# A change to a kernel

A Trainium2 kernel in raw Bass. Each change is traced through the code before it is run; then its result is given, and at the end why.

## The inputs

From the reference program:

~~~python
kernel_name = 'mk_adaln_attn_ffn_d2_seqx_r4_374d90'
~~~

The reference program's inputs, by name, type and shape:

~~~text
x: float32 [4, 512, 512]
fside_BxSxS_0: float32 [4, 512, 512]
cond_512: float32 [4, 128]
L0_cond_w: float32 [512]
L0_cond_u: float32 [512]
L0_attn_in_proj_w: float32 [2368, 512]
L0_attn_conv_w: float32 [1280, 4]
L0_attn_dt_bias: float32 [64]
L0_attn_A_log: float32 [64]
L0_attn_D: float32 [64]
L0_attn_norm_w: float32 [1024]
L0_attn_out_proj_w: float32 [512, 1024]
L0_cond2_w: float32 [512]
L0_cond2_u: float32 [512]
L0_ffn_w1: float32 [2048, 512]
L0_ffn_w2: float32 [512, 2048]
L1_cond_w: float32 [512]
L1_cond_u: float32 [512]
L1_attn_Wq: float32 [512, 2048]
L1_attn_Wk: float32 [512, 512]
L1_attn_Wv: float32 [512, 512]
L1_attn_Wo: float32 [2048, 512]
L1_cond2_w: float32 [512]
L1_cond2_u: float32 [512]
L1_ffn_W: float32 [512, 512]
L1_ffn_ln_w: float32 [512]
L1_ffn_ln_b: float32 [512]
~~~

## The kernel

This version passes the check below. Parts that the changes do not touch are left out, as marked.

~~~python
from contextlib import ExitStack
import numpy as np
import concourse.bass as bass
from concourse import mybir
F32 = mybir.dt.float32
BF16 = mybir.dt.bfloat16
ALU = mybir.AluOpType
ACT = mybir.ActivationFunctionType
AX = mybir.AxisListType
P = 128
B, S, C = 4, 512, 512
CT = C // P
TT = S // P
HID, STATE, HEADS, CONV, CHUNK = 1024, 128, 64, 4, 64
# ... lines 15 to 19 left out
QH, KVH, HD = 32, 8, 64
QT = QH * HD // P
# ... lines 22 to 24 left out
def apart(eng, k):
    eng.sem_inc(k.apart[eng.engine], 1)
# ... lines 27 to 35 left out
class Cond:
    def __init__(self, nc, work, cin, xs, setup, which, mid=None):
        self.nc, self.setup, self.which, self.cin, self.xs = nc, setup, which, cin, xs
        self.mid = cin if mid is None else mid
        self.slots = r = work.shape[1] // 6
        self.f, self.ek, self.e, self.ekv, self.nb, self.db = (work[:, r * i:r * i + r, :] for i in range(6))
        self.ve, self.df, self.nf = self.f, self.ek, self.ekv
        self.past = B * (which - setup.first)
        (self.x_landed, self.clamped, self.exps, self.products, self.scanned, self.sums, self.den_ready, self.inverse,
# ... lines 45 to 47 left out
    def sync(self, sp, b, f_dram):
        n = b + self.past
        for j in range(CT):
            if j >= self.slots:
                sp.wait_ge(self.sums, n * 8 + 2 * (j - self.slots + 1))
                apart(sp, self.setup)
# ... lines 54 to 57 left out
        self.nc.scalar.preload_act_table_set(EXP_LN)
    def scalar(self, act, b, pairs=False):
        nc, n = self.nc, b + self.past
        def exps(j):
            q = j % self.slots
            act.wait_ge(self.clamped, n * 8 + 2 * j + 2)
            nc.scalar.activation(self.ek[:, q, :], self.ek[:, q, :], ACT.Exp).then_inc(self.exps, 1)
            yield
            nc.scalar.activation(self.e[:, q, :], self.e[:, q, :], ACT.Exp).then_inc(self.exps, 1)
            yield
        def inverse(j):
            q = j % self.slots
            act.wait_ge(self.den_ready, n * 4 + j + 1)
            nc.scalar.activation(self.df[:, q, :], self.df[:, q, :], ACT.Ln).then_inc(self.ln_done, 1)
            yield
            act.wait_ge(self.ln_done, n * 4 + j + 1)
            nc.scalar.activation(self.df[:, q, :], self.df[:, q, :], ACT.Exp, scale=-1.0).then_inc(self.inverse, 1)
            yield
        if pairs:
            for j in range(0, CT, 2):
                yield from exps(j)
                yield from exps(j + 1)
                yield from inverse(j)
                yield from inverse(j + 1)
            return
        lag = self.slots - 1
        for j in range(CT + lag):
            if j < CT:
                yield from exps(j)
            if j >= lag:
                yield from inverse(j - lag)
    def gpsimd(self, pool, b, pairs=False):
        nc, n = self.nc, b + self.past
        def products(j):
            q = j % self.slots
            pool.wait_ge(self.exps, n * 8 + 2 * j + 2)
            pool.wait_ge(self.f_landed[j % 2], n * 32 + 16 * (j // 2) + 16)
            nc.gpsimd.tensor_tensor(self.ekv[:, q, :], self.ek[:, q, :], self.f[:, q, :], ALU.mult).then_inc(self.products, 1)
            yield
            nc.gpsimd.tensor_tensor(self.e[:, q, :], self.e[:, q, :], self.ek[:, q, :], ALU.subtract).then_inc(self.products, 1)
            yield
            pool.wait_ge(self.products, n * 12 + 3 * j + 2)
            nc.gpsimd.tensor_tensor(self.ve[:, q, :], self.e[:, q, :], self.f[:, q, :], ALU.mult).then_inc(self.products, 1)
            yield
        def sums(j):
            q = j % self.slots
            pool.wait_ge(self.scanned, n * 16 + 4 * j + 1)
            nc.gpsimd.tensor_tensor(self.db[:, q, :], self.db[:, q, :], self.e[:, q, :], ALU.add).then_inc(self.sums, 1)
            yield
            pool.wait_ge(self.scanned, n * 16 + 4 * j + 2)
            nc.gpsimd.tensor_tensor(self.nb[:, q, :], self.nb[:, q, :], self.ve[:, q, :], ALU.add).then_inc(self.sums, 1)
            yield
        if pairs:
            for j in range(0, CT, 2):
                yield from products(j)
                yield from products(j + 1)
                yield from sums(j)
                yield from sums(j + 1)
            return
        lag = self.slots - 1
        for j in range(CT + lag):
            if j < CT:
                yield from products(j)
            if j >= lag:
                yield from sums(j - lag)
    def gate_vector(self, v, b, tiles=range(CT)):
        n = b + self.past
        for j in tiles:
            v.wait_ge(self.sigmoid, n + 1)
            v.wait_ge(self.quotient, n * 4 + j + 1)
            self.nc.vector.tensor_tensor(self.cin[:, j, :], self.mid[:, j, :], self.xs[:, j, :], ALU.mult).then_inc(self.ready, 1)
    def vector(self, v, b, pairs=False):
        nc, setup, w, n = self.nc, self.setup, self.which, b + self.past
        one = bass.ds(b, 1) if not isinstance(b, int) else slice(b, b + 1)
        def clamp(j):
            q = j % self.slots
            v.wait_ge(self.f_landed[j % 2], n * 32 + 16 * (j // 2) + 16)
            if j >= self.slots:
                v.wait_ge(self.sums, n * 8 + 2 * (j - self.slots) + 2)
                v.wait_ge(self.quotient, n * 4 + j - self.slots + 1)
            nc.vector.tensor_scalar(self.ek[:, q, :], self.f[:, q, :], 30.0, None, ALU.min).then_inc(self.clamped, 1)
            nc.vector.tensor_scalar(self.e[:, q, :], self.f[:, q, :], setup.u[:, w, j:j + 1], 30.0, ALU.add, ALU.min).then_inc(self.clamped, 1)
        def finish(j):
            q = j % self.slots
            v.wait_ge(self.inverse, n * 4 + j + 1)
            nc.vector.scalar_tensor_tensor(out=self.mid[:, j, :], in0=self.nf[:, q, :], scalar=setup.gain[:, one],
                                           in1=self.df[:, q, :], op0=ALU.mult, op1=ALU.mult).then_inc(self.quotient, 1)
            yield
        def clamp_(j):
            clamp(j)
            yield
        def scan(j, out, x, back):
            q = j % self.slots
            decay = setup.decay[:, w, j, one].broadcast_to([P, S])
            way = slice(None, None, -1) if back else slice(None)
            nc.vector.tensor_tensor_scan(out[:, q, way], decay, x[:, q, way], 0.0, ALU.mult, ALU.add).then_inc(self.scanned, 1)
        def sums(j):
            q = j % self.slots
            v.wait_ge(self.sums, n * 8 + 2 * j + 2)
            v.wait_ge(self.scanned, n * 16 + 4 * j + 4)
            nc.vector.tensor_tensor(self.df[:, q, :], self.df[:, q, :], self.db[:, q, :], ALU.add).then_inc(self.order, 1)
            yield
            nc.vector.tensor_tensor(self.nf[:, q, :], self.nf[:, q, :], self.nb[:, q, :], ALU.add).then_inc(self.order, 1)
            v.wait_ge(self.order, n * 8 + 2 * j + 2)
            nc.vector.tensor_scalar(self.df[:, q, :], self.df[:, q, :], 1e-8, None, ALU.max).then_inc(self.den_ready, 1)
            yield
        def scans(j):
# ... lines 165 to 173 stand in the diff
            v.wait_ge(self.scanned, n * 16 + 4 * j + 2)
            scan(j, self.nf, self.ekv, False)
            yield
        def middle(j):
            yield from scans(j)
            yield from sums(j)
        if pairs:
            for j in range(0, CT, 2):
                for step in (clamp_, scans, sums, finish):
                    yield from step(j)
                    yield from step(j + 1)
        elif self.slots == 1:
            for j in range(CT):
                clamp(j)
                yield
                yield from middle(j)
                yield from finish(j)
        else:
            for j in range(CT + 2):
                if j >= 2:
                    yield from finish(j - 2)
                if j < CT:
                    clamp(j)
                    yield
                if 1 <= j <= CT:
                    yield from middle(j - 1)
def whole(part):
    for _ in part:
        pass
def some(part, count):
    for _ in range(count):
        next(part, None)
def passes(eng, body):
    body(0, True)
    with eng.Fori(1, B - 1) as b:
        body(b, True)
    body(B - 1, False)
class Consts:
    pass
def setup_phase(nc, ctx, a):
    k = Consts()
    k.apart = {e.engine: ctx.enter_context(nc.semaphore(f"apart_{n}"))
               for n, e in (("sync", nc.sync), ("tensor", nc.tensor), ("gpsimd", nc.gpsimd))}
    k.cond_sems = [ctx.enter_context(nc.semaphore(f"cond_{n}")) for n in (
        "x_landed clamped exps products scanned sums den_ready inverse sigmoid ready order quotient ln_done f_landed0 f_landed1").split()]
    k.ident = ctx.enter_context(nc.sbuf_tensor("ident", [P, P], F32))
    k.identb = ctx.enter_context(nc.sbuf_tensor("identb", [P, P], BF16))
# ... lines 221 to 266 left out
def mamba_phase(nc, a, k, x_in, x_out):
    with ExitStack() as c:
        def sb(n, shape, dt=F32):
            return c.enter_context(nc.sbuf_tensor("m_" + n, shape, dt))
        def sem(n):
            return c.enter_context(nc.semaphore("m_" + n))
        win = sb("win", [P, CT, 2 * HID + 2 * STATE + HEADS])
        wout = sb("wout", [P, HT, C])
        convw = sb("convw", [P, 10, CONV])
        dvec = sb("dvec", [P, HT])
        normw = sb("normw", [P, HT])
        dtb = sb("dtb", [HEADS, 2])
        aneg = sb("aneg", [HEADS, 1])
        reset = sb("reset", [HEADS, S])
        expand = sb("expand", [P, HT, P])
        sel = sb("sel", [P, HEADS], BF16)
        selmask = sb("selmask", [P, HEADS, CHUNK], BF16)
        ind = sb("ind", [3 * NCH, TT, P], BF16)
        i64 = sb("i64", [HEADS, HEADS])
        cin = sb("cin", [P, CT, S])
        xc = sb("xc", [P, 10, S])
        xeo = sb("xeo", [P, 2, 2, TT, P])
        y = sb("y", [P, HT, S])
        xdec = y[:, :, :].rearrange("p m (t e) -> p (m t) e", t=TT)
        btok = sb("btok", [P, TT, 2, STATE])
        rows = sb("rows", [3 * NCH, HEADS * CHUNK], BF16)
        work = sb("work", [P, 20, S])
        prev = work[:, 0:14, :].rearrange("p (n h) e -> p n (h e)", h=2)
        dt_v, dt_e, dt_u, dt_l, dt_t, dA, dAc, dd = (work[0:HEADS, i, :] for i in range(8))
        r1, r2 = work[0:HEADS, 8, :], work[0:HEADS, 9, :]
        dtd = work[:, 18, :]
        dtt = sb("dtt", [P, TT, P])
        eacc = sb("eacc", [P, S])
        parts = sb("parts", [HEADS, 3, S], BF16)
        neg12 = sb("neg12", [P, S], BF16)
        neg3i = sb("neg3i", [P, S], BF16)
        cdd = work[0:HEADS, 10, :].rearrange("p (n h) -> p n h", n=NCH)
        cd = work[:, 19, :].rearrange("p (n h) -> p n h", n=NCH)
        cd8 = sb("cd8", [HEADS, NCH])
        cbs = sb("cbs", [P, TT, CHUNK])
        xpad = sb("xpad", [P, 2, CONV - 1 + S])
        acc = sb("acc", [P, 2, S])
        lmat = sb("lmat", [P, 3, HPT, CHUNK])
        ex = sb("ex", [P, 2, S])
        t1 = sb("t1", [P, S])
        yt = sb("yt", [P, S])
        rinv = ex[:, 0, :]
        eps = sb("eps", [P, 1])
        xres = xpad[:, :, CONV - 1:]
        bank = [c.enter_context(nc.psum_tensor(f"m_bank{i}", [P, 512], F32)) for i in range(8)]
        scratch = a["scratch"]
# ... lines 318 to 324 stand in the diff
        pe_z = sem("pe_z")
        act_evac, act_silu, act_dt, act_exp, act_ex, act_sq, act_rinv, act_zs, act_w, act_neg = (
            sem("act_" + n) for n in "evac silu dt exp ex sq rinv zs w neg".split())
        dv_conv, dv_taps, dv_bt, dv_dtt, dv_xdec, dv_cb, dv_cd, dv_st, dv_xeo, dv_m, dv_y, dv_res, dv_order, dv_init = (
            sem("dv_" + n) for n in "conv taps bt dtt xdec cb cd st xeo m y res order init".split())
        dv_yorder, dv_parts, dv_cdsb, dv_restmp = (sem("dv_" + n) for n in "yorder parts cdsb restmp".split())
        pool_st, pool_res = sem("pool_st"), sem("pool_res")
        pool_init = sem("pool_init")
        scr_out, scr_in = sem("scr_out"), sem("scr_in")
        res_in = [sem("res_in0"), sem("res_in1")]
        stored = sem("stored")
        NORDER = 9
        block = c.enter_context(nc.Block())
        @block.sync
        def _(sp):
            cond0.sync_x(sp, 0, x_in)
            cond0.sync(sp, 0, a["fT"])
            for dst, src in ((dtb[:, :], a["dtb"]), (convw[:, :, :], a["convw"]), (reset[:, :], a["reset"]), (dvec[:, :], a["dvec"]),
                             (sel[:, :], a["sel"]), (i64[:, :], a["ident"][0:64, 0:64]), (neg3i[64:128, :], a["i64rep"]),
                             (normw[:, :], a["normw"]), (wout[:, :, :], a["woutT"]), (expand[:, :, :], a["expand"]),
                             (selmask[:, :, :], a["selmask"]), (ind[:, :, :], a["ind"])):
                sp.dma_start(dst, src).then_inc(weights, 16)
            def batch(b, ahead):
                sp.wait_ge(dv_parts, b * 7 + 5)
                apart(sp, k)
                sp.dma_start(scratch.rearrange("k h t -> h k t"), parts[:, :, :]).then_inc(scr_out, 16)
                sp.wait_ge(scr_out, b * 16 + 16)
                apart(sp, k)
                sp.wait_ge(pe_seg, b * 32)
                apart(sp, k)
                for i in range(3):
                    sp.dma_start(rows[i * NCH:(i + 1) * NCH, :].rearrange("c (h l) -> c h l", h=HEADS),
                                 scratch[i, :, :].rearrange("h (c l) -> c h l", c=NCH)).then_inc(scr_in, 16)
                if ahead:
                    sp.wait_ge(pe_z, b * HT + HT)
                    apart(sp, k)
                    sp.wait_ge(pool_st, b * 6 + 6)
                    apart(sp, k)
                    cond.sync(sp, b + 1, a["fT"])
                    sp.wait_ge(pe_yo, b * HT + HT)
                    apart(sp, k)
                    cond.sync_x(sp, b + 1, x_in)
                sp.wait_ge(dv_conv, b * 10 + 10)
                apart(sp, k)
                for o in range(CT):
                    if o >= 2:
                        sp.wait_ge(dv_res, b * CT + o - 1)
                        apart(sp, k)
                        sp.wait_ge(stored, b * 64 + 16 * (o - 1))
                        apart(sp, k)
                    sp.dma_start(xres[:, o % 2, :], x_in[b, o * P:(o + 1) * P, :]).then_inc(res_in[o % 2], 16)
                    if o >= 1:
                        sp.wait_ge(dv_res, b * CT + o)
                        apart(sp, k)
                        sp.dma_start(x_out[b, (o - 1) * P:o * P, :], xres[:, (o - 1) % 2, :]).then_inc(stored, 16)
                sp.wait_ge(dv_res, b * CT + CT)
                apart(sp, k)
                sp.dma_start(x_out[b, (CT - 1) * P:CT * P, :], xres[:, (CT - 1) % 2, :]).then_inc(stored, 16)
                sp.wait_ge(stored, b * 64 + 64)
                apart(sp, k)
            passes(sp, batch)
        @block.tensor
        def _(pe):
            pe.wait_ge(win_landed, 16)
            pe.wait_ge(pool_init, 3)
            def batch(b, ahead):
# ... lines 391 to 464 left out
                for m in range(HT):
# ... lines 466 to 484 left out
                    for t in range(TT):
                        n = m * TT + t
                        pe.wait_ge(dv_m, b * 32 + n + 1)
                        apart(pe, k)
                        for par in range(2):
                            for hp in range(4):
                                for q in range(2):
                                    mm = nc.tensor.matmul(
                                        bank[5 + q][32 * hp:32 * hp + 32, t * CHUNK:(t + 1) * CHUNK],
                                        xeo[64 * q:64 * q + 64, m % 2, par, t, 32 * hp:32 * hp + 32],
                                        lmat[64 * q:64 * q + 64, n % 3, 2 * hp + par, :], start=(par == 0), stop=(par == 1))
# ... lines 496 to 511 left out
        def _(act):
# ... lines 513 to 519 left out
            def batch(b, ahead):
# ... lines 521 to 524 left out
                def conv_in(i):
# ... lines 526 to 530 left out
                    else:
                        act.wait_ge(pe_ssq, b * HT)
                        act.wait_ge(stored, b * 64)
# ... lines 534 to 610 left out
        def _(v):
# ... lines 612 to 623 left out
            def batch(b, ahead):
# ... lines 625 to 693 left out
                for m in range(HT):
# ... lines 695 to 697 left out
                    for par in range(2):
                        nc.vector.tensor_tensor(
                            xeo[:, m % 2, par, :, :].rearrange("p t (hp r e) -> p t hp r e", r=2, e=HP)[:, :, :, par, :],
                            bank[4][:, :].rearrange("p (t hp r e) -> p t hp r e", t=TT, r=2, e=HP)[:, :, :, par, :],
                            dtt[:, :, HPT * m:HPT * m + HPT].rearrange("p t (hp r) -> p t hp r", r=2)[:, :, :, par].unsqueeze(3).broadcast_to([P, TT, 4, HP]),
                            ALU.mult).then_inc(dv_xeo, 1)
                    for t in range(TT):
# ... lines 705 to 708 left out
                        if n >= FIRST:
                            some(later, PIECES[(n - FIRST) % TILE] + (n > FIRST and (n - FIRST) % TILE == 0))
# ... lines 711 to 726 left out
                for o in range(CT):
# ... lines 728 to 730 left out
                    v.wait_ge(res_in[o % 2], b * 32 + 16 * (o // 2) + 16)
                    nc.vector.tensor_tensor(xres[:, o % 2, :], xres[:, o % 2, :], tmp, ALU.add).then_inc(dv_res, 1)
# ... lines 733 to 743 left out
def ffn0_phase(nc, a, k, x_in, x_out):
    with ExitStack() as c:
        def sb(n, shape, dt=F32):
            return c.enter_context(nc.sbuf_tensor("f_" + n, shape, dt))
        def sem(n):
            return c.enter_context(nc.semaphore("f_" + n))
# ... lines 750 to 754 left out
        work = sb("work", [P, 12, S])
# ... lines 756 to 766 left out
        xres = sb("xres", [P, CT, S])
# ... lines 768 to 771 left out
        cond = Cond(nc, work, cin, sb("xs", [P, CT, S]), k, 1, mid=sb("mid", [P, CT, S]))
        w_landed, res_in, stored = sem("w_landed"), sem("res_in"), sem("stored")
        pe_sum, pe_x, pe_xq, pe_m1, pe_hq, pe_m2, pe_o = (sem("pe_" + n) for n in "sum x xq m1 hq m2 o".split())
# ... lines 775 to 783 left out
        def _(sp):
            cond.sync_x(sp, 0, x_in)
# ... lines 786 to 788 left out
            def batch(b, ahead):
                if ahead:
                    sp.wait_ge(cond.ready, (b + cond.past) * CT + CT)
                    apart(sp, k)
                    cond.sync_x(sp, b + 1, x_in)
                    cond.sync(sp, b + 1, a["fT"])
                sp.dma_start(xres[:, :, :], x_in[b, :, :].rearrange("(j p) t -> p j t", p=P)).then_inc(res_in, 16)
                sp.wait_ge(dv_o, b * TT + TT)
                apart(sp, k)
                sp.dma_start(x_out[b, :, :].rearrange("(j p) t -> p j t", p=P), xres[:, :, :]).then_inc(stored, 16)
                sp.wait_ge(stored, b * 16 + 16)
                apart(sp, k)
            passes(sp, batch)
        @block.tensor
        def _(pe):
# ... lines 804 to 806 left out
            def batch(b, ahead):
# ... lines 808 to 846 left out
                def out(t):
# ... lines 848 to 851 left out
                    mm.then_inc(pe_o, 1)
# ... lines 853 to 864 left out
        def _(act):
            cond.gate_scalar(act, 0)
            whole(cond.scalar(act, 0))
            def batch(b, ahead):
# ... lines 869 to 886 left out
                def last(t):
                    act.wait_ge(pe_m2, b * TT + t + 1)
                    act.wait_ge(dv_scale[1], b * TT + t + 1)
                    if t >= 2:
                        act.wait_ge(pe_o, b * TT + t - 1)
# ... lines 892 to 924 left out
        def _(v):
# ... lines 926 to 938 left out
            def batch(b, ahead):
# ... lines 940 to 951 left out
                    link(nc.vector.reciprocal(s[6], s[5]))
                    link(nc.vector.tensor_scalar(s[7], s[6], 127.0, s[4], ALU.mult, ALU.mult))
                    nc.vector.tensor_scalar(s[8], s[5], wsc[:, 6 + i:7 + i], None, ALU.mult).then_inc(dv_scale[i], 1)
                    link(nc.vector.tensor_scalar(rounded, src, s[7], ROUND, ALU.mult, ALU.add))
                    link(nc.vector.tensor_scalar(rounded, rounded, ROUND + 127.0, ROUND - 128.0, ALU.min, ALU.max))
                    nc.vector.tensor_scalar(whole, rounded, ROUND, None, ALU.subtract).then_inc(done, 1)
                def first(t):
                    v.wait_ge(pe_x, b * TT + t + 1)
                    nc.vector.tensor_copy(xr[:, t % 2, :], x_ps[:, :]).then_inc(dv_xt, 1)
                    v.wait_ge(dv_xt, b * TT + t + 1)
                    quantize(t, 0, xr[:, t % 2, :], C, xr[:, t % 2, :], xqt[:, t % 2, :], dv_xq)
                def second(t):
                    q = t % 2
                    v.wait_ge(act_gelu, b * TT + t + 1)
                    quantize(t, 1, h[:, q, :], INNER, h[:, q, :], hqt[:, q, :], dv_hq)
                    for i in range(2):
                        v.wait_ge(pe_hq, b * 2 * TT + 2 * t + i + 1)
                        nc.vector.tensor_copy(hq[:, q, 8 * i:8 * i + 8, :].rearrange("p j e -> p (j e)"), hq_ps[i][:, :]).then_inc(dv_ht, 1)
                def last(t):
                    v.wait_ge(pe_o, b * TT + t + 1)
                    if t == 0:
                        v.wait_ge(res_in, b * 16 + 16)
                    nc.vector.tensor_tensor(xres[:, :, t * P:(t + 1) * P], xres[:, :, t * P:(t + 1) * P],
                                            o_ps[:, :].rearrange("p (j e) -> p j e", j=CT), ALU.add).then_inc(dv_o, 1)
                first(0)
                for t in range(TT):
                    if t + 1 < TT:
                        first(t + 1)
                    if t % 2 == 0:
                        some(later, 2 if t == 0 else 4)
                    else:
                        some(later, 8)
                    second(t)
                    if t % 2:
                        some(later, 4)
                    if t:
                        last(t - 1)
                last(TT - 1)
                link.close()
                whole(later)
                if ahead:
                    cond.gate_vector(v, b + 1)
            passes(v, batch)
def attn_phase(nc, a, k, x_in, x_out):
    with ExitStack() as c:
        def sb(n, shape, dt=F32):
            return c.enter_context(nc.sbuf_tensor("a_" + n, shape, dt))
        def sem(n):
            return c.enter_context(nc.semaphore("a_" + n))
        NP_ = 5
        LAG = 3
        NS = 2 * QT * TT
        wq, wk, wv, wo = sb("wq", [P, CT, QH * HD]), sb("wk", [P, CT, C]), sb("wv", [P, CT, C]), sb("wo", [P, QT, C])
        cos, sin = sb("cos", [P, S]), sb("sin", [P, S])
        causal = sb("causal", [P, P], BF16)
        cin = sb("cin", [P, CT, S])
        q = sb("q", [P, QT, S])
        keys = sb("keys", [P, KVH, S])
        values = sb("values", [P, TT, C])
        work = sb("work", [P, 8 + NP_, S])
        pt = [work[:, 0:4, :], work[:, 4:8, :]]
        probs = work[:, 8:8 + NP_, :]
        swapped = pt
        cwork = sb("cwork", [P, 6, S])
        kraw = cwork[:, 0:4, :]
        xs = sb("xs", [P, CT, S])
        nmax = sb("nmax", [P, 8])
        total = sb("total", [P, 8])
        xres = sb("xres", [P, CT, S])
        bank = [c.enter_context(nc.psum_tensor(f"a_bank{i}", [P, 512], F32)) for i in range(8)]
        cond = Cond(nc, cwork, cin, xs, k, 2)
        w_landed, res_in, stored = sem("w_landed"), sem("res_in"), sem("stored")
        big_landed = [sem(n + "_landed") for n in ("wk", "wv", "wq", "wo")]
        FIRST, TILE = 6, 29
        swap = [sem("swap0"), sem("swap1")]
        pe_qkv, pe_s, pe_t, pe_o, pe_out = (sem("pe_" + n) for n in "qkv s t o out".split())
        act_qkv, act_exp, act_o = (sem("act_" + n) for n in "qkv exp o".split())
        pool_rot, pool_p, pool_zero = (sem("pool_" + n) for n in "rot p zero".split())
        dv_cos, dv_rot, dv_k, dv_max, dv_inv, dv_pt, dv_res = (sem("dv_" + n) for n in "cos rot k max inv pt res".split())
        block = c.enter_context(nc.Block())
        @block.sync
        def _(sp):
            sp.dma_start(cos[:, :], a["cos"]).then_inc(w_landed, 16)
            sp.dma_start(sin[:, :], a["sin"]).then_inc(w_landed, 16)
            sp.dma_start(causal[:, :], a["causal"]).then_inc(w_landed, 16)
            cond.sync_x(sp, 0, x_in)
            cond.sync(sp, 0, a["fT"])
            def batch(b, ahead):
                for g in range(5):
                    sp.wait_ge(act_qkv, b * 24 + (4 if g == 0 else 8 + 4 * g))
                    apart(sp, k)
                    if g >= 2:
                        sp.wait_ge(dv_rot, b * QT + 4 * (g - 2))
                        apart(sp, k)
                        sp.wait_ge(dv_k, b * 8 + 8)
                        apart(sp, k)
                    src = kraw if g == 0 else q[:, 4 * g - 4:4 * g, :]
                    for i in range(4):
                        j = i ^ 1
                        sp.dma_start(swapped[g % 2][32 * i:32 * i + 32, :, :], src[32 * j:32 * j + 32, :, :]).then_inc(swap[g % 2], 16)
                sp.wait_ge(stored, b * 16)
                apart(sp, k)
                sp.dma_start(xres[:, :, :], x_in[b, :, :].rearrange("(j p) t -> p j t", p=P)).then_inc(res_in, 16)
                if ahead:
                    sp.wait_ge(pe_qkv, b * 24 + 24)
                    apart(sp, k)
                    sp.wait_ge(dv_k, b * 8 + 8)
                    apart(sp, k)
                    cond.sync_x(sp, b + 1, x_in)
                    cond.sync(sp, b + 1, a["fT"])
                sp.wait_ge(dv_res, b * CT + CT)
                apart(sp, k)
                sp.dma_start(x_out[b, :, :].rearrange("(j p) t -> p j t", p=P), xres[:, :, :]).then_inc(stored, 16)
            passes(sp, batch)
            sp.wait_ge(stored, B * 16)
        @block.tensor
        def _(pe):
            pe.wait_ge(w_landed, 3 * 16)
            pe.wait_ge(pool_zero, 1)
            def batch(b, ahead):
                for n in range(24):
                    if n % 4 == 0 and n <= 8:
                        pe.wait_ge(big_landed[n // 4], 16)
                    if n == 0:
                        pe.wait_ge(cond.ready, (b + cond.past) * CT + CT)
                        pe.wait_ge(act_o, b * QT)
                    if n >= 2:
                        pe.wait_ge(act_qkv, b * 24 + n - 1)
                    out = bank[6 + n % 2][:, :]
                    for i in range(CT):
                        if n < 4:
                            ops = wk[:, i, n * P:(n + 1) * P], cin[:, i, :]
                        elif n < 8:
                            ops = cin[:, i, (n - 4) * P:(n - 3) * P], wv[:, i, :]
                        else:
                            ops = wq[:, i, (n - 8) * P:(n - 7) * P], cin[:, i, :]
                        mm = nc.tensor.matmul(out, *ops, start=(i == 0), stop=(i == CT - 1))
                    mm.then_inc(pe_qkv, 1)
                def scores(n):
                    u, t = n // TT, n % TT
                    i, par = u // 2, u % 2
                    kv = 2 * (i // 4) + par
                    if n == 0:
                        pe.wait_ge(dv_k, b * 8 + 8)
                        pe.wait_ge(dv_res, b * CT)
                    if t == 0 and par == 0:
                        pe.wait_ge(dv_rot, b * QT + i + 1)
                    if n >= 3:
                        pe.wait_ge(act_exp, b * NS + n - 2)
                    w = (t + 1) * P
                    nc.tensor.matmul(bank[n % 3][:, 0:w], q[:, i, t * P:(t + 1) * P], keys[:, kv, 0:w], start=True, stop=False)
                    nc.tensor.matmul(bank[n % 3][:, t * P:w], k.identb[:, :], causal[:, :], start=False, stop=True).then_inc(pe_s, 1)
                def turn(n):
                    t = n % TT
                    pe.wait_ge(pool_p, b * NS + n + 1)
                    pe.wait_ge(dv_pt, b * NS + max(n - 2, 0))
                    for j in range(t + 1):
                        mm = nc.tensor.transpose(bank[3 + n % 3][:, j * P:(j + 1) * P], probs[:, n % NP_, j * P:(j + 1) * P], k.ident[:, :])
                    mm.then_inc(pe_t, 1)
                def weigh(i):
                    pe.wait_ge(dv_pt, b * NS + 8 * i + 8)
                    pe.wait_ge(act_o, b * QT + max(i - 1, 0))
                    if i == 0:
                        pe.wait_ge(act_qkv, b * 24 + 24)
                    for j in range(TT):
                        for par in range(2):
                            kv = 2 * (i // 4) + par
                            mm = nc.tensor.matmul(bank[6 + i % 2][64 * par:64 * par + 64, j * P:S], values[:, j, kv * HD:(kv + 1) * HD],
                                                  pt[par][:, j, j * P:S], start=(j == 0), stop=(j == TT - 1))
                    mm.then_inc(pe_o, 1)
                for n in range(NS + LAG + 1):
                    if n < NS:
                        scores(n)
                    if 0 <= n - LAG < NS:
                        turn(n - LAG)
                    if n - LAG >= 1 and (n - LAG) % 8 == 0:
                        weigh((n - LAG) // 8 - 1)
                pe.wait_ge(big_landed[3], 16)
                pe.wait_ge(act_exp, b * NS + NS)
                pe.wait_ge(act_o, b * QT + QT)
                for o in range(CT):
                    if o >= 2:
                        pe.wait_ge(dv_res, b * CT + o - 1)
                    for i in range(QT):
                        mm = nc.tensor.matmul(bank[o % 2][:, :], wo[:, i, o * P:(o + 1) * P], q[:, i, :], start=(i == 0), stop=(i == QT - 1))
                    mm.then_inc(pe_out, 1)
            passes(pe, batch)
        @block.scalar
        def _(act):
            cond.gate_scalar(act, 0)
            first = cond.scalar(act, 0)
            for n, (dst, src) in enumerate(((wk[:, :, :], a["wk"]), (wv[:, :, :], a["wv"]), (wq[:, :, :], a["wq"]), (wo[:, :, :], a["wo"]))):
                next(first)
                next(first)
                act.dma_start(dst, src).then_inc(big_landed[n], 16)
            whole(first)
            def batch(b, ahead):
                later = cond.scalar(act, b + 1) if ahead else iter(())
                act.wait_ge(pe_out, b * CT)
                for n in range(24):
                    act.wait_ge(pe_qkv, b * 24 + n + 1)
                    src = bank[6 + n % 2][:, :]
                    if n < 4:
                        ins = nc.scalar.copy(kraw[:, n, :], src)
                    elif n < 8:
                        ins = nc.scalar.copy(values[:, n - 4, :], src)
                    else:
                        ins = nc.scalar.mul(q[:, n - 8, :], src, HD ** -0.5)
                    ins.then_inc(act_qkv, 1)
                def copy_out(i):
                    act.wait_ge(pe_o, b * QT + i + 1)
                    nc.scalar.copy(q[:, i, :], bank[6 + i % 2][:, :]).then_inc(act_o, 1)
                for n in range(NS):
                    w = (n % TT + 1) * P
                    act.wait_ge(dv_max, b * NS + n + 1)
                    if n >= NP_:
                        act.wait_ge(pe_t, b * NS + n - NP_ + 1)
                    if n >= 8:
                        act.wait_ge(dv_inv, b * NS + n - 7)
                    nc.scalar.activation(probs[:, n % NP_, 0:w], bank[n % 3][:, 0:w], ACT.Exp, bias=nmax[:, n % 8:n % 8 + 1],
                                         accum_out=total[:, n % 8:n % 8 + 1]).then_inc(act_exp, 1)
                    if n % 8 == 7 and n >= 15:
                        copy_out(n // 8 - 1)
                    if n >= FIRST and (n - FIRST) % TILE in (3, 4, 23, 24):
                        next(later, None)
                copy_out(QT - 1)
# ... lines 1178 to 1182 left out
        def _(pool):
            nc.gpsimd.memset(keys[:, :, :], 0.0).then_inc(pool_zero, 1)
            whole(cond.gpsimd(pool, 0))
            pool.wait_ge(w_landed, 3 * 16)
            def batch(b, ahead):
                later = cond.gpsimd(pool, b + 1) if ahead else iter(())
                for g in range(5):
                    for i in range(4):
                        pool.wait_ge(swap[g % 2], b * (192, 128)[g % 2] + 64 * (g // 2) + 64)
                        nc.gpsimd.tensor_tensor(swapped[g % 2][:, i, :], swapped[g % 2][:, i, :], sin[:, :], ALU.mult).then_inc(pool_rot, 1)
                for n in range(NS):
                    w = (n % TT + 1) * P
                    pool.wait_ge(dv_inv, b * NS + n + 1)
                    apart(pool, k)
                    nc.gpsimd.tensor_scalar(probs[:, n % NP_, 0:w], probs[:, n % NP_, 0:w], total[:, n % 8:n % 8 + 1], 1.0,
                                            ALU.mult, ALU.mult).then_inc(pool_p, 1)
                    if n >= FIRST and (n - FIRST) % TILE in (6, 8, 10, 17, 19):
                        next(later, None)
                whole(later)
            passes(pool, batch)
        @block.vector
        def _(v):
            whole(cond.vector(v, 0))
            cond.gate_vector(v, 0)
            v.wait_ge(w_landed, 3 * 16)
            v.wait_ge(pool_zero, 1)
            def batch(b, ahead):
                later = cond.vector(v, b + 1) if ahead else iter(())
                for g in range(5):
                    v.wait_ge(swap[g % 2], b * (192, 128)[g % 2] + 64 * (g // 2) + 64)
                    for i in range(4):
                        n = 4 * g + i
                        src = kraw[:, i, :] if g == 0 else q[:, n - 4, :]
                        nc.vector.tensor_tensor(src, src, cos[:, :], ALU.mult).then_inc(dv_cos, 1)
                        v.wait_ge(pool_rot, b * 20 + n + 1)
                        v.wait_ge(dv_cos, b * 20 + n + 1)
                        if g == 0:
                            for h in range(2):
                                r = slice(64 * h, 64 * h + 64)
                                nc.vector.tensor_tensor(keys[r, 2 * i + h, :], kraw[r, i, :], swapped[0][r, i, :], ALU.add).then_inc(dv_k, 1)
                        else:
                            nc.vector.tensor_tensor(src, src, swapped[g % 2][:, i, :], ALU.add).then_inc(dv_rot, 1)
                def largest(n):
                    w = (n % TT + 1) * P
                    v.wait_ge(pe_s, b * NS + n + 1)
                    nc.vector.tensor_reduce(nmax[:, n % 8:n % 8 + 1], bank[n % 3][:, 0:w], AX.X, ALU.max, negate=True).then_inc(dv_max, 1)
                def inverse(n):
                    v.wait_ge(act_exp, b * NS + n + 1)
                    nc.vector.reciprocal(total[:, n % 8:n % 8 + 1], total[:, n % 8:n % 8 + 1]).then_inc(dv_inv, 1)
                def place(n):
                    u, t = n // TT, n % TT
                    v.wait_ge(pe_t, b * NS + n + 1)
                    if u >= 2 and t == 0:
                        v.wait_ge(pe_o, b * QT + u // 2)
                    nc.vector.tensor_copy(pt[u % 2][:, 0:t + 1, t * P:(t + 1) * P],
                                          bank[3 + n % 3][:, 0:(t + 1) * P].rearrange("p (j e) -> p j e", e=P)).then_inc(dv_pt, 1)
                for n in range(NS + LAG):
                    if n < NS:
                        largest(n)
                    if 0 <= n - 1 < NS:
                        inverse(n - 1)
                    if n >= LAG:
                        place(n - LAG)
                    if n >= FIRST and (n - FIRST) % TILE in (0, 9, 12, 13, 14, 21, 22, 27):
                        next(later, None)
                whole(later)
                for o in range(CT):
                    v.wait_ge(pe_out, b * CT + o + 1)
                    if o == 0:
                        v.wait_ge(res_in, b * 16 + 16)
                    nc.vector.tensor_tensor(xres[:, o, :], xres[:, o, :], bank[o % 2][:, :], ALU.add).then_inc(dv_res, 1)
                    if ahead and o == 1:
                        cond.gate_vector(v, b + 1)
            passes(v, batch)
def ffn1_phase(nc, a, k, x_in, x_out):
    with ExitStack() as c:
        def sb(n, shape, dt=F32):
            return c.enter_context(nc.sbuf_tensor("l_" + n, shape, dt))
        def sem(n):
            return c.enter_context(nc.semaphore("l_" + n))
        w = sb("w", [P, CT, C])
        ln = sb("ln", [P, 2, CT])
        wsc = sb("wsc", [P, 4])
        mean_of = sb("mean_of", [P, P])
        eps = sb("eps", [P, 1])
        cin = sb("cin", [P, CT, S])
        work = sb("work", [P, 12, S])
        sq = sb("sq", [P, CT, S])
        rstd = sb("rstd", [P, S])
        xres = sb("xres", [P, CT, S])
        bank = [c.enter_context(nc.psum_tensor(f"l_bank{i}", [P, 512], F32)) for i in range(6)]
        cond = Cond(nc, work, cin, sb("xs", [P, CT, S]), k, 3, mid=sb("mid", [P, CT, S]))
        w_landed, res_in, stored = sem("w_landed"), sem("res_in"), sem("stored")
        pe_sum, pe_mean, pe_var, pe_out = (sem("pe_" + n) for n in "sum mean var out".split())
        act_sq, act_rstd, act_xn = (sem("act_" + n) for n in "sq rstd xn".split())
        dv_w, dv_wsum, dv_xc, dv_xn, dv_res, dv_const = (sem("dv_" + n) for n in "w wsum xc xn res const".split())
        block = c.enter_context(nc.Block())
        NW = 2 + 3
        @block.sync
        def _(sp):
            cond.sync_x(sp, 0, x_in)
            cond.sync(sp, 0, a["fT"])
            sp.dma_start(w[:, :, :], a["wf"]).then_inc(w_landed, 16)
            sp.dma_start(ln[:, 0, :], a["lnw"]).then_inc(w_landed, 16)
            sp.dma_start(ln[:, 1, :], a["lnb"]).then_inc(w_landed, 16)
            def batch(b, ahead):
                if ahead:
                    sp.wait_ge(cond.ready, (b + cond.past) * CT + CT)
                    apart(sp, k)
                    cond.sync_x(sp, b + 1, x_in)
                    cond.sync(sp, b + 1, a["fT"])
                sp.dma_start(xres[:, :, :], x_in[b, :, :].rearrange("(j p) t -> p j t", p=P)).then_inc(res_in, 16)
                sp.wait_ge(dv_res, b * CT + CT)
                apart(sp, k)
                sp.dma_start(x_out[b, :, :].rearrange("(j p) t -> p j t", p=P), xres[:, :, :]).then_inc(stored, 16)
                sp.wait_ge(stored, b * 16 + 16)
                apart(sp, k)
# ... lines 1300 to 1354 left out
        def _(v):
# ... lines 1356 to 1368 left out
            def batch(b, ahead):
# ... lines 1370 to 1380 left out
                v.wait_ge(res_in, b * 16 + 16)
                for o in range(CT):
                    v.wait_ge(pe_out, b * CT + o + 1)
                    nc.vector.tensor_tensor(xres[:, o, :], xres[:, o, :], bank[2 + o][:, :], ALU.add).then_inc(dv_res, 1)
# ... lines 1385 to 1459 left out
~~~

## The check

Each version is built for the chip and then run in the instruction-level simulator with its race detector on. The run must end, and the outputs must be finite and agree with the reference within bounds. A version can fail by a data race, a semaphore race, a deadlock, NaN or inf, wrong values, a read of memory that it has not written, or a refusal by the build. The simulator fills memory that was never written with NaN and refuses most reads of bytes that still belong to an earlier tile.

## Change 1, to the kernel above

~~~diff
--- before.py
+++ after.py
@@ -165,9 +165,10 @@
             v.wait_ge(self.exps, n * 8 + 2 * j + 2)
             scan(j, self.db, self.ek, True)
             yield
-            v.wait_ge(self.products, n * 12 + 3 * j + 3)
+            v.wait_ge(self.products, n * 12 + 3 * j + 1)
             scan(j, self.nb, self.ekv, True)
             yield
+            v.wait_ge(self.products, n * 12 + 3 * j + 2)
             v.wait_ge(self.scanned, n * 16 + 4 * j + 1)
             scan(j, self.df, self.ek, False)
             yield
@@ -318,7 +319,7 @@
         cond0 = Cond(nc, work[:, 0:12, :], cin, work[:, 12:16, :], k, 0)
         cond = Cond(nc, work[:, 14:20, :], cin, work[:, 0:4, :], k, 0)
         FIRST, TILE = 1, 7
-        PIECES = (1, 0, 1, 0, 1, 2, 2)
+        PIECES = (1, 0, 1, 1, 2, 0, 2)
         weights, win_landed = sem("weights"), sem("win_landed")
         pe_in, pe_bt, pe_dt, pe_xt1, pe_cb, pe_cd, pe_st, pe_xt2, pe_yo, pe_ex, pe_seg, pe_yd, pe_ssq, pe_out = (
             sem("pe_" + n) for n in "in bt dt xt1 cb cd st xt2 yo ex seg yd ssq out".split())
~~~

### Trace

1. The diff, hunk by hunk.
- Hunk 1, `scans(j)` on VectorE: the wait before `scan(j, self.nb, self.ekv, True)` falls from `products >= n*12+3j+3` to `+1`. A new wait `products >= n*12+3j+2` stands before `scan(j, self.df, self.ek, False)`. It touches `products`, `scanned` and slot `q` of `ek`/`df`, `ekv`/`nf`, `f`/`ve`, `e`, `nb`, `db`.
- Hunk 2, `mamba_phase`: `PIECES` goes from (1,0,1,0,1,2,2) to (1,0,1,1,2,0,2). It sets how many steps of `later` VectorE issues at each `n`.

2. Aliases and counts. `self.ve, self.df, self.nf = self.f, self.ek, self.ekv`. `products(j)` on GpSimd increments `products` three times: P1 writes `ekv` (reads `ek`, `f`); P2 writes `e` (reads `e`, `ek`); P3, behind `products >= 3j+2`, writes `ve` (reads `e`, `f`). With n=0, tile 0 gives 1, 2, 3, tile 1 gives 4, 5, 6, tile 3 gives 10, 11, 12; each batch adds 12. Scans S1 to S4 write `db`, `nb`, `df`, `nf` and raise `scanned` to 4j+1 through 4j+4.

3. Does S2 have its input? It reads `ekv` and waits for 1 (j=0), 4 (j=1), 10 (j=3), the count of P1 of that tile. Could P2 supply that count instead? The Trainium skill, "GPSIMD Engine Reference", states that an instruction completes only when all eight cores have finished it, and that each core starts the next instruction after finishing its share of the present one. P2 complete therefore implies every core is past P1, and `ekv` is ready. The write to `nb` needs the slot's earlier readers finished: the VectorE add is covered by `inverse`, the GpSimd add by `sums` in `clamp`, both before S2.

4. Does S3 overwrite `ek` under a reader? Readers are P1, P2 and S1. The new wait gives 2, 5, 11, which is P2 of tiles 0, 1, 3; P3 cannot contribute early, since it waits for that same count. `scanned >= 4j+1` covers S1. S4 overwrites `ekv`, read by S2 (`scanned >= 4j+2`) and written by P1 (count 3j+1 already seen). P3 touches neither buffer.

5. The removed `+3` wait also carried order to GpSimd. `sums(j)` has two adds. A1, `db = db + e`, waits for `scanned >= 4j+1` only; it reads `e` from P2, and P3's wait on `3j+2` sits before it on the same queue. Hunk 1 leaves that chain intact.

6. A2 is `nc.gpsimd.tensor_tensor(self.nb, self.nb, self.ve, ALU.add)` behind `pool.wait_ge(self.scanned, n*16+4*j+2)`. It reads `ve`, which P3 writes. Before the change, P3 raised `products` to 3, S2 waited for 3, `scanned` reached 2, and A2 ran: P3 was ordered before A2 by semaphores. Now `scanned` reaches 2 after `products >= 1` alone. Which wait still follows P3's increment?

7. One slot (mamba `cond`, 6 rows; attention `cwork`, 6 rows; lag 0). The GpSimd stream for j=0 is P1, P2, wait 2, P3, wait `scanned>=1`, A1, wait `scanned>=2`, A2. No wait names `products >= 3`. S1 depends on `exps` only. For j=3 the highest wait is 11, and P3 is increment 12. No semaphore links the write of `ve` to A2's read, for any tile.

8. Two slots (`cond0`, both FFN phases). With lag 1 the stream is products(0), products(1), sums(0): the wait for 5 inside products(1) covers P3 of tile 0 (count 3). The tail is products(3), sums(2), sums(3); sums(2) waits for `scanned` 9 and 10, which need `products >= 7`, and sums(3) needs `products >= 10`. P3 of tile 3 (count 12) is uncovered. With `pairs`, P3 of tiles 1 and 3 is uncovered. So the gap exists already in batch 0.

9. Does queue order close it? "GPSIMD Engine Reference" warns that consecutive Pool instructions are no barrier, for reads across cores; here each core reads its own partitions, so values could come out right. The same page ties write completion to the drained signal, not to issue. The kernel itself guards the equivalent P2-to-P3 dependency with `pool.wait_ge(self.products, ... + 2)`. A2 has no counterpart, so the pair is unordered by any wait.

10. Later users of the `f` slot: from `j >= slots` on, the reload waits on `sums`, which follows A2, and adds nothing earlier.

11. Hunk 2. Both tuples sum to 7; with the extra step at each tile boundary that is 8, matching the eight yields of a one-slot tile (clamp, four scans, two sums, finish). Offsets were clamp 0, S1 2, S2 4, S3/S4 5, sums 6; now S2 is at 3, S3/S4 at 4, sums at 6. An earlier S2 needs only P1, S3 needs P2. The ScalarE and GpSimd pacing in mamba is in left-out lines, so a cycle cannot be traced.

12. Weighing. The VectorE accesses close on the two new waits. The GpSimd write of `ve` in P3 and its read in A2 lose their only semaphore chain, on every schedule, from the first batch. A deadlock from `PIECES` is not shown by the printed lines and would come later. The forecast is a data race on the `f`/`ve` slot.

Verdict before the run: it fails with a data race (chance of passing: 27 in 100).

### Result

The version failed with a data race.

~~~text
RaceCondition: Single-core race (core 0)
READ(m_work) without proper synchronization with prior op WRITE(m_work) which is Pool instruction #37, but this READ is only synchronized with Pool instructions through #36.
Prior Instruction I-4898 :  PL TensorTensor wait:S[cond_products]>=14 out=[dt.float32@m_work_set+7168:[[10240, 128], [1, 512]]] in=[dt.float32@m_work_set+8192:[[10240, 128], [1, 512]], dt.float32@m_work_set+7168:[[10240, 128], [1, 512]]] op=AluOpType.mult  update:S[cond_products]++1
Current Instruction I-4902 :  PL TensorTensor wait:S[cond_scanned]>=18 out=[dt.float32@m_work_set+9216:[[10240, 128], [1, 512]]] in=[dt.float32@m_work_set+9216:[[10240, 128], [1, 512]], dt.float32@m_work_set+7168:[[10240, 128], [1, 512]]] op=AluOpType.add  update:S[cond_sums]++1
~~~

## Trying a fix

Steps 6 and 7 found it: Pool #37, I-4898 (`cond_products` >= 14), writes `ve` at offset 7168; I-4902 reads it behind `cond_scanned` >= 18 alone, which covers Pool only through #36. The repair must make that add wait for `products` 15, keeping both early scans.

~~~diff
--- before.py
+++ after.py
@@ -106,4 +106,5 @@
             yield
             pool.wait_ge(self.scanned, n * 16 + 4 * j + 2)
+            pool.wait_ge(self.products, n * 12 + 3 * j + 3)
             nc.gpsimd.tensor_tensor(self.nb[:, q, :], self.nb[:, q, :], self.ve[:, q, :], ALU.add).then_inc(self.sums, 1)
             yield
~~~

The add now waits for the third product of its own tile, in every slot layout. That product stands earlier on the same queue, so the wait cannot block itself, and later reloads of `f` inherit the order through `sums`. Counts stay unchanged. With two slots the next tile's increments may already be issued, but the same queue raises them. The moved `PIECES` steps may still deadlock against left-out pacing; a pass is more likely. Chance of passing: 85 in 100.

The patched version passed the check.

The run confirms that the new wait closes the race, and that the new `PIECES` passes together with it; neither hunk was tested alone, and the patched version was not run on a chip. The try's "alone, which covers Pool only through #36" is loose: the chain behind that wait reaches only product 13, through VectorE's `+1` wait, and product 14 is reached by I-4898's own wait. The new wait restores the missing order and keeps both early scans.

## Why change 1 failed

The rule comes from the message: a Pool read of an earlier Pool write needs waits that reach the writer or an explicit drain; queue order does not count. Before the change VectorE's `+3` wait ahead of the `nb` scan supplied them. Harm on a chip is unsettled: the Trainium skill, "GPSIMD Engine Reference", warns of stale reads across cores, whereas both `ve` operands cover the same partitions, so each core reads its own write.

The trace in hindsight. Steps 6 and 7 decided it, naming the `ve` write and the `nb` add in the one-slot case.

Step 8 is false in "P3 of tile 3 (count 12) is uncovered" for two slots without `pairs`: taken at n=0, VectorE's `sums(2)` waits for `sums >= 6` before `scans(3)`, and those increments come from Pool adds issued after that product, which the message's in-order count covers. So "already in batch 0", and step 12's "from the first batch", are wrong for the mamba phase, whose batch 0 uses the two-slot `cond0`. Step 12's "on every schedule" is too wide only as to slot layouts, for the same reason; in the one-slot case it holds. The one-slot attention `cond` does have the gap in its own batch 0, as step 7 shows. Step 8's `pairs` case rested on left-out call sites.

The result settles step 9: queue order does not satisfy the detector. Step 11's pacing rested on left-out lines; the patched version keeps the new `PIECES` and passed, so the deadlock that step 12 left open did not occur.

To carry over. When a cross-engine wait is lowered, list every later instruction that was ordered through it, including a GpSimd read of an earlier GpSimd write, and check, for each slot count, with and without `pairs`, that some wait still reaches the writer's increment or that of a later compute instruction on the writer's queue.
